# A change to a kernel

A Trainium2 kernel in raw Bass. Each change is traced through the code before it is run; then its result is given, and at the end why.

## The inputs

From the reference program:

~~~python
kernel_name = 'mk_decoder_postln_d1_seqx_r4_f8de18'
~~~

The reference program's inputs, by name, type and shape:

~~~text
x: float32 [8, 256, 256]
ctx_1024: float32 [8, 256, 256]
L0_attn_qkv_w: float32 [256, 768]
L0_attn_c1: float32 []
L0_attn_c2: float32 []
L0_attn_conv1_w: float32 [4, 1, 3]
L0_attn_gn_g: float32 [4]
L0_attn_gn_b: float32 [4]
L0_attn_conv2_w: float32 [1, 4, 3]
L0_attn_conv2_b: float32 [1]
L0_attn_ch_w1: float32 [256, 64]
L0_attn_ch_b1: float32 [64]
L0_attn_ch_w2: float32 [64, 256]
L0_attn_ch_b2: float32 [256]
L0_attn_proj_w: float32 [256, 256]
L0_attn_proj_b: float32 [256]
L0_xattn_Wq: float32 [256, 256]
L0_xattn_Wk: float32 [256, 256]
L0_xattn_Wv: float32 [256, 256]
L0_xattn_Wo: float32 [256, 256]
L0_xattn_W1: float32 [256, 256]
L0_xattn_b1: float32 [256]
L0_xattn_W2: float32 [256, 256]
L0_xattn_b2: float32 [256]
L0_xattn_ln1_g: float32 [256]
L0_xattn_ln1_b: float32 [256]
L0_xattn_ln2_g: float32 [256]
L0_xattn_ln2_b: float32 [256]
L0_ffn_in_proj_w: float32 [768, 256]
L0_ffn_in_proj_b: float32 [768]
L0_ffn_out_proj_w: float32 [256, 256]
L0_ffn_out_proj_b: float32 [256]
L0_ffn_ln1_g: float32 [256]
L0_ffn_ln1_b: float32 [256]
L0_ffn_ln2_g: float32 [256]
L0_ffn_ln2_b: float32 [256]
L0_ffn_w_group: float32 [256, 4]
L0_ffn_b_group: float32 [4]
L0_ffn_w_expert: float32 [4, 256, 2]
L0_ffn_b_expert: float32 [4, 2]
L0_ffn_w1: float32 [8, 256, 512]
L0_ffn_b1: float32 [8, 512]
L0_ffn_w2: float32 [8, 512, 256]
L0_ffn_b2: float32 [8, 256]
~~~

## The kernel

This version passes the check below. Parts that the changes do not touch are left out, as marked.

~~~python
from contextlib import ExitStack
import concourse.bass as bass
from concourse import mybir
# ... lines 4 to 9 stand in the diff
P = 128
B, S, D = 8, 256, 256
T = S // P
C = D // P
NT = B * T
H, HD = 16, 16
HC = H // C
G, EPG = 4, 2
E = G * EPG
F = 512
FC = F // P
CH4 = 4
R = D // 4
EPS = 1e-5
PAIRS = B // 2
TILES = NT + E - 1
ROW = 2 * D
# ... lines 27 to 32 left out
MM = ALU.mult
AD = ALU.add
SU = ALU.subtract
def build(nc, I, out):
# ... lines 37 to 41 left out
    vT_d = scratch("vT_d", (B, P, C * S))
    xc_d = scratch("xc_d", (B * S, ROW))
    outer = ExitStack()
    with outer:
        def sbo(name, shape, dt=F32):
            return outer.enter_context(nc.sbuf_tensor(name, shape, dt))
        ident = sbo("ident", [P, P])
        logit = sbo("logit", [P, NT, 12])
        stat = sbo("stat", [P, NT, 5])
        wtok = sbo("wtok", [P, T, B])
        xsum = sbo("xsum", [P, C, B])
        chan = sbo("chan", [P, C, B])
        nhalf = sbo("nhalf", [P, NT])
        bank = [outer.enter_context(nc.psum_tensor(f"bank{i}", [P, 512], F32)) for i in range(4)]
# ... lines 56 to 59 left out
        w1 = sbo("w1", [P, E, C, F])
        b2 = sbo("b2", [P, E, D])
# ... lines 62 to 78 left out
        gate_stage(nc, I, sem, ident, nhalf, stat, xsum, chan, wtok, dw, ahead, pT, pD, pS, vT_d)
        next_stage()
        attention_stage(nc, I, sem, ident, nhalf, chan, wtok, logit, dw, w1, b2, ahead, pT, pD, pW,
# ... lines 82 to 84 left out
        moe_stage(nc, I, sem, ident, nhalf, logit, w1, b2, bank, xc_d, out)
        next_stage()
def halves(t):
    return t[:, :, :].rearrange("p a b -> p (a b)")
def plain(pe, out, left, right, start=True, stop=True):
    n = len(left)
    last = None
    for c in range(n):
        last = pe.matmul(out, left[c], right[c], start=(start and c == 0), stop=(stop and c == n - 1))
    return last
def product(pe, out, left, right, start=True, stop=True):
    n = len(left)
    last = None
# ... lines 98 to 101 left out
        last = pe.matmul(out, ll, rh, start=False, stop=(stop and c == n - 1))
    return last
class Chain:
    def __init__(self, eng, semaphore, per=0, i=0, base=0):
        self.eng, self.sem, self.per, self.i, self.base, self.n = eng, semaphore, per, i, base, 0
    def __call__(self, ins):
        self.n += 1
        ins.then_inc(self.sem, 1)
        self.eng.wait_ge(self.sem, self.i * self.per + self.base + self.n)
def gate_stage(nc, I, sem, ident, nhalf, stat, xsum, chan, wtok, dw, ahead, pT, pD, pS, vT_d):
    with ExitStack() as ctx:
        def sb(name, shape, dt=F32):
            return ctx.enter_context(nc.sbuf_tensor("g_" + name, shape, dt))
# ... lines 115 to 124 left out
        tick = sb("tick", [P, 1])
        prod = sb("prod", [P, T, D])
        c12 = sb("c12", [P, 2])
        gw = {n: sb(n, s) for n, s in dict(c1w=[32, 3], c2w=[32, 3], gg=[32, 1], gb=[32, 1], cb=[8, 1],
                                           w1=[P, C, R], b1=[R, 1], w2=[R, D], b2=[P, C]).items()}
# ... lines 130 to 144 left out
        def sems(names):
            return (sem("g_" + n) for n in names.split())
        w_in, small_in, w_hi, w_lo, mask0, masks = sems("w_in small_in w_hi w_lo mask0 masks")
# ... lines 148 to 150 left out
        x_in, x_tr, x_hi, x_lo = lane("x_in"), lane("x_tr"), lane("x_hi"), lane("x_lo")
# ... lines 152 to 154 left out
        arep_ok, a_tr, st_ok, gm_mm, dev_ok, gv_mm, var_ok, rstd_ok, y_ok, y_mm = sems(
# ... lines 156 to 158 left out
        pX = pS[2:4]
# ... lines 160 to 162 left out
        def _(sp):
            sp.dma_start(w[:, :, :], I["qkv"].rearrange("(c p) n -> p c n", p=P)).then_inc(w_in, 16)
            with sp.Fori(0, PAIRS) as i:
                for l in range(2):
                    sp.wait_ge(x_tr[l], i + 1)
                    sp.dma_start(x[l][:, :, :], I["x"][bass.ds(2 * i + l, 1), :, :].rearrange(
                        "b (t p) d -> p (b t) d", p=P)).then_inc(x_in[l], 16)
            sp.dma_start(c12[:, :], I["c12"].partition_broadcast(P)).then_inc(small_in, 16)
            for n in ("c1w", "c2w", "gg", "gb", "cb", "b1", "w2", "b2"):
                sp.dma_start(gw[n][:, :], I["g_" + n]).then_inc(small_in, 16)
            sp.dma_start(gw["w1"][:, :, :], I["g_w1"].rearrange("(c p) n -> p c n", p=P)).then_inc(small_in, 16)
            for n in ORDER:
                if n not in (W_O, W_OB):
                    sp.dma_start(dw[:, n, :, :], I["wall"][n].rearrange("(c p) n -> p c n", p=P)).then_inc(dw_in, 16)
# ... lines 177 to 183 left out
            for l in range(2):
                sp.dma_start(ahead["cin"][l][:, :, :], I["ctx"][l].rearrange("(t p) d -> p t d", p=P)).then_inc(ahead_in, 16)
                sp.dma_start(ahead["x"][l][:, :, :], I["x"][l].rearrange("(t p) d -> p t d", p=P)).then_inc(ahead_in, 16)
            sp.dma_start(ahead["pos"][:, :, :], I["pe"].rearrange("(t p) d -> p t d", p=P)).then_inc(ahead_in, 16)
            sp.dma_start(ahead["rows"][:, :, :], I["rows"][0:11].rearrange("r d -> (r d)").partition_broadcast(P)
                         ).then_inc(ahead_in, 16)
            sp.dma_start(ahead["bfeat"][:, :, :], I["bfeat"]).then_inc(ahead_in, 16)
            sp.dma_start(chunk[:, :], I["chunk"]).then_inc(chunk_in, 16)
            sp.dma_start(ahead["part"][:, :], I["part"]).then_inc(ahead_in, 16)
            sp.dma_start(ahead["brow"][:, :], I["br"].partition_broadcast(P)).then_inc(ahead_in, 16)
            sp.dma_start(ahead["wr"][:, :, :], I["wr"].rearrange("(c p) n -> p c n", p=P)).then_inc(ahead_in, 16)
# ... lines 195 to 198 left out
        def _(pool):
# ... lines 200 to 205 left out
            pool.affine_select(out=ident[:, :], in_=ident[:, :], compare_op=ALU.not_equal, fill=1.0, base=0,
                               pattern=[[-1, P]], channel_multiplier=1).then_inc(masks, 1)
            pm = pairm[:, :].rearrange("p (g c) -> p g c", c=2)
            pool.affine_select(out=pm, in_=pm, compare_op=ALU.is_ge, fill=0.0, base=0,
                               pattern=[[-2, 16], [0, 2]], channel_multiplier=1).then_inc(masks, 1)
            for m in (selb, selq):
                pool.affine_select(out=m[:, :], in_=m[:, :], compare_op=ALU.is_ge, fill=0.0, base=0,
                                   pattern=[[-CH4, B]], channel_multiplier=1).then_inc(masks, 1)
            pool.wait_ge(masks, 4)
            pool.affine_select(out=pm, in_=pm, compare_op=ALU.is_ge, fill=0.0, base=1,
                               pattern=[[2, 16], [0, 2]], channel_multiplier=-1).then_inc(masks, 1)
            for m in (selb, selq):
                pool.affine_select(out=m[:, :], in_=m[:, :], compare_op=ALU.is_ge, fill=0.0, base=CH4 - 1,
                                   pattern=[[CH4, B]], channel_multiplier=-1).then_inc(masks, 1)
# ... lines 220 to 222 left out
        def _(pe):
# ... lines 224 to 290 left out
        def _(act):
# ... lines 292 to 324 left out
        def _(dve):
# ... lines 326 to 395 left out
            step(dve.tensor_scalar(hid0[:, :], pS[2][0:R, 0:B], 1.0 / S, gw["b1"][:, 0:1], MM, AD))
# ... lines 397 to 399 left out
            w1, w2 = gw["c1w"], gw["c2w"]
# ... lines 401 to 425 left out
                last = dve.tensor_scalar(ze[0][:, c, :], pS[3][:, c * B:(c + 1) * B], gw["b2"][:, c:c + 1], None, AD)
# ... lines 427 to 496 left out
def attention_stage(nc, I, sem, ident, nhalf, chan, wtok, logit, dw, w1, b2, ahead, pT, pD, pW,
                    vT_d, xc_d):
    with ExitStack() as ctx:
        def sb(name, shape, dt=F32):
            return ctx.enter_context(nc.sbuf_tensor("a_" + name, shape, dt))
        def both(name, shape, dt=F32):
            return [sb(f"{name}{l}", shape, dt) for l in range(2)]
        cin, x, pos, rows, brow, bfeat, chunk_r, part, wr = (
# ... lines 505 to 517 left out
        var, rstd = both("var", [P, T]), both("rstd", [P, T])
        tick = sb("tick", [P, 1])
        def one(name):
            return sem("a_" + name)
# ... lines 522 to 531 left out
        rs_ok = lane("rs_ok", 5)
# ... lines 533 to 585 left out
        def _(sp):
# ... lines 587 to 665 left out
        def _(pool):
            opened(pool, cin_ok, xb_ok, rs_ok, q_ok, x1b_ok, x2b_ok, x4b_ok, x4f_ok)
            ones = Chain(pool, ones_ok)
# ... lines 669 to 722 left out
        def _(pe):
# ... lines 724 to 732 left out
            def warm(bank, n):
                for _ in range(n):
                    pe.matmul(bank[:, 0:S], ident[:, :], dw[:, W_K, 0, :], start=True, stop=True)
# ... lines 736 to 740 left out
            def bias(n, bank):
# ... lines 742 to 937 left out
        def _(act):
# ... lines 939 to 974 left out
            def first(i, l, n):
                if n == 1:
# ... lines 977 to 981 left out
                    for c in range(C):
                        last_ = act.activation(thv[l][:, c, :], vT[l][:, c, :], ACT.Copy,
                                               scale=chan[:, c, 2 * i + l:2 * i + l + 1])
# ... lines 985 to 1000 left out
            def middle(i, l, n):
# ... lines 1002 to 1009 left out
                elif n == 10:
                    act.wait_ge(mm_w1[l].s, mm_w1[l].at(i, 0))
                    act.activation(halves(th[l]), pD[l][:, :], ACT.Relu).then_inc(hi_r[l].s, 1)
# ... lines 1013 to 1031 left out
        def _(dve):
# ... lines 1033 to 1068 left out
            def scaled(i, l, k, y, done, bias=None, out=None):
                dve.wait_ge(rs_ok[l].s, rs_ok[l].at(i, k))
# ... lines 1071 to 1081 left out
            def attention(i, l, a, beside):
                beside(0)
                for r in range(ROUNDS):
                    jj, t = divmod(r, T)
                    dve.wait_ge(s1.s, s1.at(i, number(l, a) + r))
                    dve.tensor_reduce(nmax[l][:, t, :].rearrange("p (h c q e) -> p h q c e", h=HALVES, c=C, q=2)[
                                          :, jj // 2, jj % 2, :, :],
                                      pW[r % 2][:, :].rearrange("p (c e s) -> p c e s", c=C, e=2),
                                      AX.X, ALU.max, negate=True).then_inc(mx.s, 1)
# ... lines 1091 to 1098 left out
            def maxima_lo(i, l, a, h):
                dve.wait_ge(mx_hi[l].s, mx_hi[l].at(i, 2 * a + h))
                dve.tensor_tensor(mrow[:, h, 1, :], pT[l][0:HC, h * S:(h + 1) * S],
                                  mrow[:, h, 0, :].bitcast(F32), SU).then_inc(mx_lo[l].s, 1)
# ... lines 1103 to 1137 left out
            def middle(i, l, n):
# ... lines 1139 to 1142 left out
                elif n == 5:
                    scaled(i, l, 1, x2, ln1, bias=R_XB1)
# ... lines 1145 to 1158 left out
                elif n == 26:
                    dve.wait_ge(mm_v[l].s, mm_v[l].at(i, 1))
                    dve.tensor_tensor(va[l][:, :, :, 0:HD],
                                      pD[l][:, :].rearrange("p (t h d) -> p t h d", t=T, h=H),
                                      rows[:, R_BV, :].rearrange("p (h d) -> p h d", h=H).unsqueeze(1
                                          ).to_broadcast([P, T, H, HD]), AD).then_inc(va_b[l].s, 1)
            def last(i, l, n):
                if n == 4:
                    dve.wait_ge(mm_o[l].s, mm_o[l].at(i, 1))
                    normed(i, l, pD, R_FG1, cen_o, 1)
                elif n == 5:
                    scaled(i, l, 4, x2, ln1, bias=R_FB1)
                elif n == 9:
                    dve.wait_ge(mm_r[l].s, mm_r[l].at(i, 0))
                    dve.tensor_tensor(logit[:, (2 * i + l) * T:(2 * i + l + 1) * T, :],
                                      pD[l][:, 0:T * 12].rearrange("p (t n) -> p t n", t=T),
                                      brow[:, :].unsqueeze(1).to_broadcast([P, T, 12]), AD).then_inc(lg_ok[l].s, 1)
            walk(dve, AT_DVE, attention, own, tail, first, middle, last)
XB, UB = 11, 4
AHEAD = 8
def moe_stage(nc, I, sem, ident, nhalf, logit, w1, b2, bank, xc_d, out):
    with ExitStack() as ctx:
        def sb(name, shape, dt=F32):
            return ctx.enter_context(nc.sbuf_tensor("m_" + name, shape, dt))
# ... lines 1183 to 1235 stand in the diff
            if c >= 0:
# ... lines 1237 to 1304 stand in the diff
                    done(pe, xT_ok, c)
                    for k in range(C):
                        last = pe.transpose(pX[l][:, k * P:(k + 1) * P], xs[(c + 2) % XB][:, k * P:(k + 1) * P], ident[:, :])
# ... lines 1308 to 1336 stand in the diff
            act.wait_ge(g_in, 1)
# ... lines 1338 to 1470 stand in the diff
                done(dve, z_ok, c - 2)
                dve.tensor_tensor(y[c % 2][:, :], pY[c % 2][:, 0:D], b2[:, bass.ds(e, 1), :].rearrange("p o f -> p (o f)"), AD
                                  ).then_inc(y_ok, 1)
            def first_b(c):
                done(dve, y_ok, c)
                done(dve, c_ok, c - 2)
                dve.scalar_tensor_tensor(z[c % 2][:, :], y[c % 2][:, :], gates[:, c:c + 1], xs[c % XB][:, 0:D],
                                         MM, AD).then_inc(z_ok, 1)
            def first_c(c):
                done(dve, z_ok, c)
                dve.bn_stats(bn1[c % 2][:, :], z[c % 2][:, :]).then_inc(s1_ok, 1)
            def first_d(c):
                done(dve, s1_ok, c)
# ... lines 1484 to 1497 stand in the diff
                dve.bn_stats(bn2[c % 2][:, :], u[c % UB][:, :]).then_inc(s2_ok, 1)
            def second_c(c):
                done(dve, s2_ok, c)
# ... lines 1501 to 1514 stand in the diff
                if there(c - 3):
                    shift(c - 3)
                if there(c - 1):
                    first_a(c - 1)
                if there(c - 2):
                    second_c(c - 2)
                if there(c - 1):
                    first_b(c - 1)
                if there(c - 2):
                    second_d(c - 2)
                if there(c - 1):
                    first_c(c - 1)
                    first_d(c - 1)
                    first_e(c - 1)
def layouts(inputs):
    import numpy as np
# ... lines 1531 to 1534 left out
    a["g_c1w"] = np.tile(g["L0_attn_conv1_w"].reshape(CH4, 3), (B, 1))
    a["g_c2w"] = np.tile(g["L0_attn_conv2_w"].reshape(CH4, 3), (B, 1))
    a["g_gg"] = np.tile(g["L0_attn_gn_g"].reshape(CH4, 1), (B, 1))
    a["g_gb"] = np.tile(g["L0_attn_gn_b"].reshape(CH4, 1), (B, 1))
    a["g_cb"] = np.tile(g["L0_attn_conv2_b"].reshape(1, 1), (B, 1))
# ... lines 1540 to 1551 left out
    a["wr"] = np.concatenate([f_("w_group"), f_("w_expert").transpose(1, 0, 2).reshape(D, E)], 1)
    a["br"] = np.concatenate([f_("b_group"), f_("b_expert").reshape(E)])
    a["bfeat"] = np.stack([x_("b1"), by_head(bi[0:D]), by_head(bi[D:2 * D])], 1).reshape(C, P, 3).transpose(0, 2, 1)
    a["bfeat"] = np.concatenate([a["bfeat"]] * 2)
    a["chunk"] = np.tile(np.repeat(np.eye(C, dtype=np.float32), S, axis=1), (2, 1))
    a["part"] = np.repeat(np.eye(2, dtype=np.float32), C, axis=0)
    a["rows"] = np.stack([g["L0_attn_proj_b"], x_("b2"), bi[2 * D:], f_("out_proj_b"), x_("ln1_g"), x_("ln1_b"),
                          x_("ln2_g"), x_("ln2_b"), f_("ln1_g"), f_("ln1_b"), f_("ln2_b"), f_("ln2_g")])
    a["w1"], a["b1"], a["w2"], a["b2"] = f_("w1"), f_("b1"), f_("w2"), f_("b2")
    a["cst"] = np.concatenate([P * np.arange(NT), np.arange(TILES)]).astype(np.float32)
    pos = np.arange(S, dtype=np.float32)[:, None]
# ... lines 1563 to 1568 left out
def kernel(**inputs):
# ... lines 1570 to 1572 left out
    arrays, I = {}, {}
    for name, a in layouts(inputs).items():
        arrays[f"in_{name}_dram"] = a
        I[name] = nc.dram_tensor(f"in_{name}_dram", a.shape, mybir.dt.from_np(a.dtype), kind="ExternalInput").ap()
# ... lines 1577 to 1580 left out
~~~

## The check

Each version is built for the chip and then run in the instruction-level simulator with its race detector on. The run must end, and the outputs must be finite and agree with the reference within bounds. A version can fail by a data race, a semaphore race, a deadlock, NaN or inf, wrong values, a read of memory that it has not written, or a refusal by the build. The simulator fills memory that was never written with NaN and refuses most reads of bytes that still belong to an earlier tile.

## Change 1, to the kernel above

~~~diff
--- before.py
+++ after.py
@@ -4,6 +4,7 @@
 F32 = mybir.dt.float32
 F32R = mybir.dt.float32r
 I32 = mybir.dt.int32
+BF16 = mybir.dt.bfloat16
 ALU = mybir.AluOpType
 ACT = mybir.ActivationFunctionType
 AX = mybir.AxisListType
@@ -1183,53 +1184,64 @@
         def some(n, name, shape, dt=F32):
             return [sb(f"{name}{l}", shape, dt) for l in range(n)]
         w2 = sb("w2", [P, E, FC, D])
-        b1 = sb("b1", [P, E, F])
-        past = sb("past", [P, NT, TILES + 1])
-        want = sb("want", [P, NT, 3, TILES])
-        place = sb("place", [P, NT, P])
-        line = sb("line", [P, P])
-        gate = sb("gate", [P, NT])
-        gates = sb("gates", [P, TILES])
-        free = sb("free", [P, TILES])
+        b1r = sb("b1r", [E * FC, P])
+        b1T = sb("b1T", [P, E, FC])
         gain = sb("gain", [P, D])
         cst = sb("cst", [P, NT + TILES])
-        low, ones = sb("low", [P, P]), sb("ones", [P, P])
-        gl, gx, gp, raw, ohg = (sb(n, [P, NT, G]) for n in "gl gx gp raw ohg".split())
-        el, ee, ep, pick = (sb(n, [P, NT, G, EPG]) for n in "el ee ep pick".split())
-        esel, ohe = sb("esel", [P, NT, EPG]), sb("ohe", [P, NT, EPG])
-        r16 = some(6, "r", [P, NT])
-        em, es = sb("em", [P, NT, G]), sb("es", [P, NT, G])
-        oh = sb("oh", [P, NT, E])
-        cum = some(2, "cum", [P, NT, E])
-        rank = sb("rank", [P, NT, E])
+        ones, nup = sb("ones", [P, P], BF16), sb("nup", [P, P], BF16)
+        weight = sb("weight", [P, E])
+        keep = sb("keep", [P, E, NT])
+        one9 = sb("one9", [P, E + 1])
+        floor = sb("floor", [P, TILES])
+        line, pnum = sb("line", [P, P]), sb("pnum", [P, 2])
+        gmax, emax = sb("gmax", [P, NT]), sb("emax", [P, NT, G])
+        raw, rawe = sb("raw", [P, NT, G]), sb("rawe", [P, NT, E])
+        key, key2, kmax = sb("key", [P, NT, E]), sb("key2", [P, NT, E]), sb("kmax", [P, NT])
+        oh = sb("oh", [P, NT, E], BF16)
+        cum, rank, rank2 = sb("cum", [P, E, NT]), sb("rank", [P, E, NT]), sb("rank2", [P, E, NT])
         cmp_n = sb("cmp_n", [P, E, NT])
-        ntile = some(4, "ntile", [P, E])
-        start = sb("start", [P, E])
-        cmp_t = sb("cmp_t", [P, TILES, E])
-        texp = sb("texp", [P, TILES])
-        texp_i = sb("texp_i", [P, TILES], I32)
-        after, token = sb("after", [P, 1]), sb("token", [P, NT])
+        ntile, edge = sb("ntile", [P, E + 1]), sb("edge", [P, E + 1])
+        pos, tile1, slot = sb("pos", [P, NT]), sb("tile1", [P, NT]), sb("slot", [P, NT])
+        past = sb("past", [P, NT, TILES + 1])
+        want = sb("want", [P, NT, 3, TILES], BF16)
+        place = sb("place", [P, NT, P], BF16)
+        cmp_t, texp, texp_i = sb("cmp_t", [P, TILES, E]), sb("texp", [P, TILES]), sb("texp_i", [P, TILES], I32)
         ids, oids = sb("ids", [P, TILES], I32), sb("oids", [P, TILES], I32)
+        idf, free = sb("idf", [P, TILES]), sb("free", [P, TILES])
+        gl, gx, gs = sb("gl", [P, NT, G]), sb("gx", [P, NT, G]), sb("gs", [P, NT])
+        el, ee, es = sb("el", [P, NT, G, EPG]), sb("ee", [P, NT, G, EPG]), sb("es", [P, NT, G])
+        esel, et, gate = sb("esel", [P, NT, E]), some(2, "et", [P, NT]), sb("gate", [P, NT])
+        wantg = sb("wantg", [P, NT, TILES])
+        place32 = sb("place32", [P, NT, P])
+        gates = sb("gates", [P, TILES])
         xs = some(XB, "xs", [P, ROW])
-        xT, hb, hT = some(2, "xT", [P, C, P]), some(2, "hb", [P, F]), some(2, "hT", [P, FC, P])
+        xT, hT = some(2, "xT", [P, C, P]), some(2, "hT", [P, FC, P])
+        w1t = some(2, "w1t", [P, C, F])
         y, z, u, o = some(2, "y", [P, D]), some(2, "z", [P, D]), some(UB, "u", [P, D]), some(2, "o", [P, D])
         bn1, bn2 = some(2, "bn1", [P, 6]), some(2, "bn2", [P, 6])
         mv1, mv2 = some(2, "mv1", [P, 2]), some(UB, "mv2", [P, 2])
-        var1, var2 = some(2, "var1", [P, 1]), some(UB, "var2", [P, 1])
-        rstd1, rstd2, mr = some(2, "rstd1", [P, 1]), some(UB, "rstd2", [P, 1]), some(UB, "mr", [P, 1])
-        tick = sb("tick", [P, 1])
+        var, rstd, mr = some(UB, "var", [P, 2]), some(UB, "rstd", [P, 2]), some(UB, "mr", [P, 1])
         def one(name):
             return sem("m_" + name)
-        w_in, b_in, c_in, m0, masks, cst_in = (one(n) for n in "w_in b_in c_in m0 masks cst_in".split())
-        g_in, g_ex, e_in, e_ex, oh_ok, cnt_mm, line_mm, want_ok, place_ok, id_mm, id_ok, oid_ok, tab_ok, rch = (
-            one(n) for n in "g_in g_ex e_in e_ex oh_ok cnt_mm line_mm want_ok place_ok id_mm id_ok oid_ok tab_ok rch".split())
+        w_in, b_in, c_in, cst_in, m0, weight_ok, masks, keep_ok = (
+            one(n) for n in "w_in b_in c_in cst_in m0 weight_ok masks keep_ok".split())
+        gmax_ok, emax_ok, raw_ok, rawe_ok, key_ok, key2_ok, kmax_ok, oh_ok = (
+            one(n) for n in "gmax_ok emax_ok raw_ok rawe_ok key_ok key2_ok kmax_ok oh_ok".split())
+        g_in, g_ex, e_in, e_ex, gs_ok, es_ok, line_mm, cnt_mm, b1_tr, b1_ok = (
+            one(n) for n in "g_in g_ex e_in e_ex gs_ok es_ok line_mm cnt_mm b1_tr b1_ok".split())
+        cum_ok, cmp_ok, rank_ok, ntile_ok, edge_ok, rank2_ok, pos_ok, past_ok, tile_ok, slot_ok = (
+            one(n) for n in "cum_ok cmp_ok rank_ok ntile_ok edge_ok rank2_ok pos_ok past_ok tile_ok slot_ok".split())
+        pnum_ok, floor_ok, line_ok, want_ok, wantp_ok, wantn_ok, place_ok, place32_ok = (
+            one(n) for n in "pnum_ok floor_ok line_ok want_ok wantp_ok wantn_ok place_ok place32_ok".split())
+        id_mm, id_ok, oid_ok, tab_ok, gate_ok, wantg_ok, gate_mm, gates_ok, tch, gch = (
+            one(n) for n in "id_mm id_ok oid_ok tab_ok gate_ok wantg_ok gate_mm gates_ok tch gch".split())
         xs_in = [one(f"xs_in{b}") for b in range(XB)]
         out_w = [one(f"out_w{l}") for l in range(2)]
-        x_tr, h_mm, h_tr, y_mm, xT_ok, hb_ok, hT_ok, o_ok, rs1_ok, rs2_ok = (
-            one(n) for n in "x_tr h_mm h_tr y_mm xT_ok hb_ok hT_ok o_ok rs1_ok rs2_ok".split())
+        x_tr, h_mm, y_mm, xT_ok, w1_ok, hT_ok, o_ok, rs_ok = (
+            one(n) for n in "x_tr h_mm y_mm xT_ok w1_ok hT_ok o_ok rs_ok".split())
         y_ok, z_ok, s1_ok, a1_ok, c_ok, var1_ok, u_ok, s2_ok, a2_ok, var2_ok, mr_ok = (
             one(n) for n in "y_ok z_ok s1_ok a1_ok c_ok var1_ok u_ok s2_ok a2_ok var2_ok mr_ok".split())
-        pX, pH, pHT, pY = bank[0:2], bank[2:4], bank[4:6], bank[6:8]
+        pX, pH, pG, pY = bank[0:2], bank[2:4], bank[4:6], bank[6:8]
         def there(c):
             return 0 <= c < TILES
         def done(eng, semaphore, c):
@@ -1237,68 +1249,97 @@
                 eng.wait_ge(semaphore, c + 1)
         def expert(eng, c):
             return eng.value_load(texp_i[0:1, c:c + 1], min_val=0, max_val=E - 1)
+        def flat(t):
+            return t[:, :, :].rearrange("p a b -> p (a b)")
         block = ctx.enter_context(nc.Block())
         @block.sync
         def _(sp):
             sp.dma_start(cst[:, :], I["cst"].partition_broadcast(P)).then_inc(cst_in, 16)
-            sp.dma_start(b1[:, :, :], I["b1"].partition_broadcast(P)).then_inc(b_in, 16)
-            sp.dma_start(w2[:, :, :, :], I["w2"].rearrange("e (c p) f -> p e c f", p=P)).then_inc(w_in, 16)
+            sp.dma_start(b1r[:, :], I["b1"].rearrange("e (m p) -> (e m) p", p=P)).then_inc(b_in, 16)
+            for e in range(E):
+                sp.dma_start(w2[:, e, :, :], I["w2"][e].rearrange("(c p) f -> p c f", p=P)).then_inc(w_in, 16)
             for l in range(2):
                 sp.wait_ge(out_w[l], 16 * ((TILES + 1 - l) // 2))
         @block.gpsimd
         def _(pool):
-            pool.memset(low[:, :], 1.0).then_inc(m0, 1)
+            for e in range(E):
+                last = pool.memset(weight[:, e:e + 1], float(E - e))
+            last.then_inc(weight_ok, 1)
             pool.memset(ones[:, :], 1.0).then_inc(m0, 1)
-            pool.wait_ge(m0, 2)
-            pool.affine_select(out=low[:, :], in_=low[:, :], compare_op=ALU.is_ge, fill=0.0, base=-1,
-                               pattern=[[1, P]], channel_multiplier=-1).then_inc(masks, 1)
+            pool.memset(nup[:, :], -1.0).then_inc(m0, 1)
+            pool.memset(keep[:, :, :], 1.0).then_inc(m0, 1)
+            pool.memset(one9[:, :], 1.0).then_inc(m0, 1)
+            pool.memset(ntile[:, 0:1], 0.0).then_inc(m0, 1)
+            pool.memset(past[:, :, TILES:TILES + 1], 0.0).then_inc(m0, 1)
+            pool.wait_ge(m0, 6)
+            pool.affine_select(out=nup[:, :], in_=nup[:, :], compare_op=ALU.is_ge, fill=0.0, base=0,
+                               pattern=[[-1, P]], channel_multiplier=1).then_inc(masks, 1)
+            pool.memset(keep[:, :, 0:1], 0.0).then_inc(keep_ok, 1)
             def gather(c):
                 done(pool, u_ok, c - XB)
                 pool.indirect_dma_start(out=xs[c % XB][:, :], out_offset=None, in_=xc_d,
                                         in_offset=bass.IndirectOffsetOnAxis(ap=ids[:, c:c + 1], axis=0)
                                         ).then_inc(xs_in[c % XB], 16)
+            def powers(c):
+                a, b = (0 if there(c) else 1), (2 if there(c - 1) else 1)
+                if there(c):
+                    done(pool, var1_ok, c)
+                if there(c - 1):
+                    done(pool, var2_ok, c - 1)
+                done(pool, o_ok, c - 1 - UB)
+                pool.tensor_tensor(rstd[c % UB][:, a:b], var[c % UB][:, a:b], nhalf[:, a:b], ALU.pow).then_inc(rs_ok, 1)
             pool.wait_ge(id_ok, 1)
             for c in range(AHEAD):
                 gather(c)
             flat_out = out.rearrange("b s d -> (b s) d")
-            for c in range(TILES + 4):
+            for c in range(TILES + 2):
                 if there(c + AHEAD):
                     gather(c + AHEAD)
-                if there(c):
-                    done(pool, var1_ok, c)
-                    pool.tensor_tensor(rstd1[c % 2][:, :], var1[c % 2][:, :], nhalf[:, 0:1], ALU.pow).then_inc(rs1_ok, 1)
-                if there(c - 1):
-                    done(pool, var2_ok, c - 1)
-                    done(pool, o_ok, c - 1 - UB)
-                    pool.tensor_tensor(rstd2[(c - 1) % UB][:, :], var2[(c - 1) % UB][:, :], nhalf[:, 0:1], ALU.pow
-                                       ).then_inc(rs2_ok, 1)
-                if there(c - 3):
-                    if c == 3:
+                if c <= TILES:
+                    powers(c)
+                if there(c - 2):
+                    if c == 2:
                         pool.wait_ge(oid_ok, 1)
-                    done(pool, o_ok, c - 3)
+                    done(pool, o_ok, c - 2)
                     pool.indirect_dma_start(out=flat_out, out_offset=bass.IndirectOffsetOnAxis(
-                                                ap=oids[:, c - 3:c - 2], axis=0),
-                                            in_=o[(c - 3) % 2][:, :], in_offset=None, bounds_check=B * S - 1,
-                                            oob_is_err=False).then_inc(out_w[(c - 3) % 2], 16)
+                                                ap=oids[:, c - 2:c - 1], axis=0),
+                                            in_=o[c % 2][:, :], in_offset=None, bounds_check=B * S - 1,
+                                            oob_is_err=False).then_inc(out_w[c % 2], 16)
         @block.tensor
         def _(pe):
-            pe.wait_ge(m0, 2)
+            def warm(n):
+                for _ in range(n):
+                    pe.matmul(pY[1][:, 0:D], ident[:, :], b2[:, 0, :], start=True, stop=True)
+            warm(6)
+            pe.wait_ge(m0, 6)
             pe.wait_ge(masks, 1)
-            pe.matmul(bank[5][:, 0:P], ones[:, :], low[:, :], start=True, stop=True).then_inc(line_mm, 1)
+            pe.matmul(pG[1][:, 0:P], ones[:, :], nup[:, :], start=True, stop=True).then_inc(line_mm, 1)
+            pe.wait_ge(b_in, 16)
+            pe.transpose(pH[0][:, 0:E * FC], b1r[:, :], ident[0:E * FC, 0:E * FC]).then_inc(b1_tr, 1)
             pe.wait_ge(oh_ok, 1)
-            flat = oh[:, :, :].rearrange("p n e -> p (n e)")
-            pe.matmul(bank[6][:, 0:NT * E], low[:, :], flat, start=True, stop=True)
-            pe.matmul(bank[7][:, 0:NT * E], ones[:, :], flat, start=True, stop=True).then_inc(cnt_mm, 1)
-            pe.wait_ge(want_ok, 3)
+            by_expert = oh[:, :, :].rearrange("p n e -> p e n")
+            pe.matmul(pY[0][:, 0:NT * E].rearrange("p (e n) -> p e n", e=E), ones[:, :], by_expert, start=True, stop=True)
+            pe.matmul(pG[0][:, 0:NT * E].rearrange("p (e n) -> p e n", e=E), nup[:, :], by_expert, start=True, stop=True
+                      ).then_inc(cnt_mm, 1)
+            warm(10)
+            pe.wait_ge(want_ok, 1)
+            pe.wait_ge(wantp_ok, 1)
+            pe.wait_ge(wantn_ok, 1)
             for n in range(NT):
                 if n % 4 == 0:
                     pe.wait_ge(place_ok, n // 4 + 1)
-                last = pe.matmul(bank[0][:, 0:3 * TILES], place[:, n, :], want[:, n, :, :].rearrange("p k c -> p (k c)"),
+                last = pe.matmul(pX[0][:, 0:3 * TILES], place[:, n, :], want[:, n, :, :].rearrange("p k c -> p (k c)"),
                                  start=(n == 0), stop=(n == NT - 1))
             last.then_inc(id_mm, 1)
+            pe.wait_ge(wantg_ok, 1)
+            pe.wait_ge(place32_ok, 1)
+            for n in range(NT):
+                last = pe.matmul(pG[1][:, 0:TILES], place32[:, n, :], wantg[:, n, :], start=(n == 0), stop=(n == NT - 1))
+            last.then_inc(gate_mm, 1)
             pe.wait_ge(tab_ok, 1)
             pe.wait_ge(oid_ok, 1)
-            for c in range(-2, TILES + 1):
+            pe.wait_ge(b1_ok, 1)
+            for c in range(-2, TILES):
                 if there(c + 2):
                     l = c % 2
                     pe.wait_ge(xs_in[(c + 2) % XB], 16 * ((c + 2) // XB + 1))
@@ -1308,29 +1349,22 @@
                     last.then_inc(x_tr, 1)
                 if there(c + 1):
                     l = (c + 1) % 2
-                    e = expert(pe, c + 1)
-                    done(pe, hb_ok, c - 1)
+                    done(pe, hT_ok, c - 1)
                     done(pe, xT_ok, c + 1)
-                    plain(pe, pH[l][:, :], [xT[l][:, k, :] for k in range(C)],
-                          [w1[:, bass.ds(e, 1), k, :].rearrange("p o f -> p (o f)") for k in range(C)]
-                          ).then_inc(h_mm, 1)
-                if there(c - 1):
-                    l = (c - 1) % 2
-                    e = expert(pe, c - 1)
-                    done(pe, y_ok, c - 3)
-                    done(pe, hT_ok, c - 1)
-                    if c == 1:
-                        pe.wait_ge(w_in, 16)
+                    done(pe, w1_ok, c + 1)
+                    for m in range(FC):
+                        plain(pe, pH[l][:, m * P:(m + 1) * P], [w1t[l][:, k, m * P:(m + 1) * P] for k in range(C)],
+                              [xT[l][:, k, :] for k in range(C)]).then_inc(h_mm, 1)
+                if there(c):
+                    l = c % 2
+                    e = expert(pe, c)
+                    done(pe, y_ok, c - 2)
+                    done(pe, hT_ok, c)
+                    if c == 0:
+                        pe.wait_ge(w_in, 16 * E)
                     plain(pe, pY[l][:, 0:D], [hT[l][:, k, :] for k in range(FC)],
                           [w2[:, bass.ds(e, 1), k, :].rearrange("p o f -> p (o f)") for k in range(FC)]
                           ).then_inc(y_mm, 1)
-                if there(c):
-                    l = c % 2
-                    done(pe, hb_ok, c)
-                    done(pe, hT_ok, c - 2)
-                    for k in range(FC):
-                        last = pe.transpose(pHT[l][:, k * P:(k + 1) * P], hb[l][:, k * P:(k + 1) * P], ident[:, :])
-                    last.then_inc(h_tr, 1)
         @block.scalar
         def _(act):
             act.dma_start(gain[:, :], I["rows"][R_FG2].partition_broadcast(P)).then_inc(c_in, 16)
@@ -1338,133 +1372,147 @@
             act.activation(gx[:, :, :], gl[:, :, :], ACT.Exp).then_inc(g_ex, 1)
             act.wait_ge(e_in, 1)
             act.activation(ee[:, :, :, :], el[:, :, :, :], ACT.Exp).then_inc(e_ex, 1)
-            for c in range(-2, TILES + 4):
+            act.wait_ge(b1_tr, 1)
+            act.activation(flat(b1T), pH[0][:, 0:E * FC], ACT.Copy).then_inc(b1_ok, 1)
+            act.wait_ge(want_ok, 1)
+            act.wait_ge(pnum_ok, 2)
+            act.activation(want[:, :, 0, :], want[:, :, 2, :], ACT.Copy, scale=pnum[:, 1:2]).then_inc(wantp_ok, 1)
+            act.wait_ge(place_ok, 4)
+            act.activation(flat(place32), flat(place), ACT.Copy).then_inc(place32_ok, 1)
+            act.wait_ge(tab_ok, 1)
+            e = {}
+            for c in range(2):
+                e[c] = expert(act, c)
+                act.activation(halves(w1t[c]), w1[:, bass.ds(e[c], 1), :, :].rearrange("p o c f -> p (o c f)"), ACT.Copy
+                               ).then_inc(w1_ok, 1)
+            for c in range(-2, TILES + 2):
                 if there(c + 2):
                     l = c % 2
                     done(act, x_tr, c + 2)
-                    done(act, h_mm, c)
+                    done(act, h_mm, 4 * c + 3)
                     act.activation(halves(xT[l]), pX[l][:, 0:D], ACT.Copy).then_inc(xT_ok, 1)
-                if there(c):
-                    l = c % 2
-                    done(act, h_tr, c)
-                    done(act, y_mm, c - 2)
-                    act.activation(halves(hT[l]), pHT[l][:, :], ACT.Relu).then_inc(hT_ok, 1)
-                if there(c - 3):
-                    k = c - 3
+                if c >= 0 and there(c + 2):
+                    e[c % 2] = expert(act, c + 2)
+                    act.activation(halves(w1t[l]), w1[:, bass.ds(e[c % 2], 1), :, :].rearrange("p o c f -> p (o c f)"),
+                                   ACT.Copy).then_inc(w1_ok, 1)
+                if there(c - 2):
+                    k = c - 2
                     done(act, mr_ok, k)
                     if k >= 2:
                         act.wait_ge(out_w[k % 2], 16 * (k // 2))
-                    act.activation(o[k % 2][:, :], u[k % UB][:, :], ACT.Identity, scale=rstd2[k % UB][:, 0:1],
+                    act.activation(o[k % 2][:, :], u[k % UB][:, :], ACT.Identity, scale=rstd[(k + 1) % UB][:, 1:2],
                                    bias=mr[k % UB][:, 0:1]).then_inc(o_ok, 1)
+                if there(c + 1):
+                    l = (c + 1) % 2
+                    done(act, y_mm, c - 1)
+                    for m in range(FC):
+                        done(act, h_mm, 4 * (c + 1) + m)
+                        last = act.activation(hT[l][:, m, :], pH[l][:, m * P:(m + 1) * P], ACT.Relu,
+                                              bias=b1T[:, bass.ds(e[l], 1), m:m + 1].rearrange("p o m -> p (o m)"))
+                    last.then_inc(hT_ok, 1)
         @block.vector
         def _(dve):
-            step = Chain(dve, rch)
-            def flat(t):
-                return t[:, :, :].rearrange("p a b -> p (a b)")
             lg = logit[:, :, 0:G]
             le = logit[:, :, G:G + E].rearrange("p n (g e) -> p n g e", g=G)
-            step(dve.tensor_reduce(r16[0][:, :], lg, AX.X, ALU.max))
-            dve.tensor_tensor(gl[:, :, :], lg, r16[0][:, :].unsqueeze(2).to_broadcast([P, NT, G]), SU).then_inc(g_in, 1)
-            step(dve.tensor_reduce(em[:, :, :], le, AX.X, ALU.max))
-            dve.tensor_tensor(el[:, :, :, :], le, em[:, :, :].unsqueeze(3).to_broadcast([P, NT, G, EPG]), SU
+            by_group = lambda t: t[:, :, :].rearrange("p n (g e) -> p n g e", g=G)
+            dve.tensor_reduce(gmax[:, :], lg, AX.X, ALU.max).then_inc(gmax_ok, 1)
+            dve.tensor_reduce(emax[:, :, :], le, AX.X, ALU.max).then_inc(emax_ok, 1)
+            dve.wait_ge(emax_ok, 1)
+            dve.tensor_tensor(by_group(rawe), le, emax[:, :, :].unsqueeze(3).to_broadcast([P, NT, G, EPG]), ALU.is_ge
+                              ).then_inc(rawe_ok, 1)
+            dve.wait_ge(gmax_ok, 1)
+            dve.tensor_tensor(raw[:, :, :], lg, gmax[:, :].unsqueeze(2).to_broadcast([P, NT, G]), ALU.is_ge
+                              ).then_inc(raw_ok, 1)
+            dve.wait_ge(weight_ok, 1)
+            dve.wait_ge(rawe_ok, 1)
+            dve.tensor_tensor(key[:, :, :], rawe[:, :, :], weight[:, :].unsqueeze(1).to_broadcast([P, NT, E]), MM
+                              ).then_inc(key_ok, 1)
+            dve.tensor_tensor(gl[:, :, :], lg, gmax[:, :].unsqueeze(2).to_broadcast([P, NT, G]), SU).then_inc(g_in, 1)
+            dve.wait_ge(raw_ok, 1)
+            dve.wait_ge(key_ok, 1)
+            dve.tensor_tensor(by_group(key2), by_group(key), raw[:, :, :].unsqueeze(3).to_broadcast([P, NT, G, EPG]), MM
+                              ).then_inc(key2_ok, 1)
+            dve.tensor_tensor(el[:, :, :, :], le, emax[:, :, :].unsqueeze(3).to_broadcast([P, NT, G, EPG]), SU
                               ).then_inc(e_in, 1)
+            dve.wait_ge(key2_ok, 1)
+            dve.tensor_reduce(kmax[:, :], key2[:, :, :], AX.X, ALU.max).then_inc(kmax_ok, 1)
+            dve.wait_ge(kmax_ok, 1)
+            dve.tensor_tensor(oh[:, :, :], key2[:, :, :], kmax[:, :].unsqueeze(2).to_broadcast([P, NT, E]), ALU.is_equal
+                              ).then_inc(oh_ok, 1)
+            dve.wait_ge(masks, 1)
+            dve.tensor_reduce(pnum[:, 0:1], nup[:, :], AX.X, AD, negate=True).then_inc(pnum_ok, 1)
+            dve.wait_ge(cst_in, 16)
+            dve.tensor_scalar(floor[:, :], cst[:, NT:], float(P), None, MM).then_inc(floor_ok, 1)
+            dve.wait_ge(pnum_ok, 1)
+            dve.tensor_scalar(pnum[:, 1:2], pnum[:, 0:1], -1.0, None, AD).then_inc(pnum_ok, 1)
+            dve.wait_ge(line_mm, 1)
+            dve.tensor_copy(line[:, :], pG[1][:, 0:P]).then_inc(line_ok, 1)
+            dve.wait_ge(cnt_mm, 1)
+            dve.wait_ge(keep_ok, 1)
+            dve.tensor_tensor_scan(flat(cum), flat(keep), pY[0][:, 0:NT * E], 0.0, MM, AD).then_inc(cum_ok, 1)
+            dve.wait_ge(cum_ok, 1)
+            dve.tensor_tensor(cmp_n[:, :, :], cum[:, :, NT - 1:NT].to_broadcast([P, E, NT]),
+                              cst[:, 0:NT].unsqueeze(1).to_broadcast([P, E, NT]), ALU.is_gt).then_inc(cmp_ok, 1)
+            dve.tensor_tensor(flat(rank), flat(cum), pG[0][:, 0:NT * E], AD).then_inc(rank_ok, 1)
+            dve.wait_ge(cmp_ok, 1)
+            dve.tensor_reduce(ntile[:, 1:E + 1], cmp_n[:, :, :], AX.X, AD).then_inc(ntile_ok, 1)
+            dve.wait_ge(m0, 6)
+            dve.wait_ge(ntile_ok, 1)
+            dve.tensor_tensor_scan(edge[:, :], one9[:, :], ntile[:, :], 0.0, MM, AD).then_inc(edge_ok, 1)
+            dve.wait_ge(rank_ok, 1)
+            dve.wait_ge(edge_ok, 1)
+            dve.scalar_tensor_tensor(rank2[:, :, :], edge[:, 0:E].unsqueeze(2).to_broadcast([P, E, NT]), float(P),
+                                     rank[:, :, :], MM, AD).then_inc(rank2_ok, 1)
+            dve.wait_ge(rank2_ok, 1)
+            dve.tensor_tensor(rank[:, :, :], rank2[:, :, :], oh[:, :, :].rearrange("p n e -> p e n"), MM).then_inc(rank_ok, 1)
+            dve.wait_ge(rank_ok, 2)
+            dve.tensor_reduce(pos[:, :], rank[:, :, :].rearrange("p e n -> p n e"), AX.X, AD).then_inc(pos_ok, 1)
+            dve.wait_ge(floor_ok, 1)
+            dve.wait_ge(pos_ok, 1)
+            over = past[:, :, 0:TILES]
+            dve.tensor_tensor(over, pos[:, :].unsqueeze(2).to_broadcast([P, NT, TILES]),
+                              floor[:, :].unsqueeze(1).to_broadcast([P, NT, TILES]), ALU.is_ge).then_inc(past_ok, 1)
+            dve.wait_ge(past_ok, 1)
+            dve.tensor_tensor(want[:, :, 2, :], over, past[:, :, 1:], SU).then_inc(want_ok, 1)
+            dve.tensor_reduce(tile1[:, :], over, AX.X, AD).then_inc(tile_ok, 1)
+            dve.wait_ge(want_ok, 1)
+            dve.tensor_tensor(want[:, :, 1, :], want[:, :, 2, :], cst[:, 0:NT].unsqueeze(2).to_broadcast([P, NT, TILES]), MM
+                              ).then_inc(wantn_ok, 1)
+            dve.wait_ge(tile_ok, 1)
+            dve.scalar_tensor_tensor(slot[:, :], tile1[:, :], -float(P), pos[:, :], MM, AD).then_inc(slot_ok, 1)
+            dve.wait_ge(line_ok, 1)
+            dve.wait_ge(slot_ok, 1)
+            for n in range(0, NT, 4):
+                dve.tensor_tensor(place[:, n:n + 4, :], line[:, :].unsqueeze(1).to_broadcast([P, 4, P]),
+                                  slot[:, n:n + 4].unsqueeze(2).to_broadcast([P, 4, P]), ALU.is_equal).then_inc(place_ok, 1)
+            step = Chain(dve, tch)
+            step(dve.tensor_tensor(cmp_t[:, :, :], cst[:, NT:].unsqueeze(2).to_broadcast([P, TILES, E]),
+                                   edge[:, 1:].unsqueeze(1).to_broadcast([P, TILES, E]), ALU.is_ge))
+            step(dve.tensor_reduce(texp[:, :], cmp_t[:, :, :], AX.X, AD))
+            dve.tensor_scalar(texp_i[:, :], texp[:, :], float(E - 1), None, ALU.min).then_inc(tab_ok, 1)
+            dve.wait_ge(id_mm, 1)
+            dve.tensor_tensor(ids[:, :], pX[0][:, 0:TILES], pX[0][:, TILES:2 * TILES], AD).then_inc(id_ok, 1)
+            step = Chain(dve, gch)
             dve.wait_ge(g_ex, 1)
-            step(dve.tensor_reduce(r16[1][:, :], gx[:, :, :], AX.X, AD))
-            step(dve.reciprocal(r16[2][:, :], r16[1][:, :]))
-            step(dve.tensor_tensor(gp[:, :, :], gx[:, :, :], r16[2][:, :].unsqueeze(2).to_broadcast([P, NT, G]), MM))
-            step(dve.tensor_reduce(r16[3][:, :], gp[:, :, :], AX.X, ALU.max))
-            step(dve.tensor_tensor(raw[:, :, :], gp[:, :, :], r16[3][:, :].unsqueeze(2).to_broadcast([P, NT, G]),
-                                   ALU.is_ge))
-            def col(t, j):
-                return t[:, :, j:j + 1].rearrange("p n o -> p (n o)")
-            step(dve.tensor_copy(col(ohg, 0), col(raw, 0)))
-            step(dve.tensor_scalar(r16[4][:, :], col(raw, 0), -1.0, 1.0, MM, AD))
-            for j in range(1, G):
-                step(dve.tensor_tensor(col(ohg, j), col(raw, j), r16[4][:, :], MM))
-                step(dve.tensor_tensor(r16[4][:, :], r16[4][:, :], col(ohg, j), SU))
+            dve.tensor_reduce(gs[:, :], gx[:, :, :], AX.X, AD).then_inc(gs_ok, 1)
             dve.wait_ge(e_ex, 1)
             step(dve.tensor_reduce(es[:, :, :], ee[:, :, :, :], AX.X, AD))
-            step(dve.reciprocal(flat(em), flat(es)))
-            step(dve.tensor_tensor(ep[:, :, :, :], ee[:, :, :, :],
-                                   em[:, :, :].unsqueeze(3).to_broadcast([P, NT, G, EPG]), MM))
-            step(dve.tensor_tensor(pick[:, :, :, :], ep[:, :, :, :],
-                                   ohg[:, :, :].unsqueeze(3).to_broadcast([P, NT, G, EPG]), MM))
-            step(dve.tensor_reduce(esel[:, :, :], pick[:, :, :, :].rearrange("p n g e -> p n e g"), AX.X, AD))
-            step(dve.tensor_reduce(r16[5][:, :], esel[:, :, :], AX.X, ALU.max))
-            step(dve.tensor_tensor(col(ohe, 0), col(esel, 0), col(esel, 1), ALU.is_ge))
-            step(dve.tensor_scalar(col(ohe, 1), col(ohe, 0), -1.0, 1.0, MM, AD))
-            step(dve.tensor_tensor(gate[:, :], r16[3][:, :], r16[5][:, :], MM))
-            dve.tensor_tensor(oh[:, :, :].rearrange("p n (g e) -> p n g e", g=G),
-                              ohg[:, :, :].unsqueeze(3).to_broadcast([P, NT, G, EPG]),
-                              ohe[:, :, :].unsqueeze(2).to_broadcast([P, NT, G, EPG]), MM).then_inc(oh_ok, 1)
-            dve.wait_ge(masks, 1)
-            dve.wait_ge(cst_in, 16)
-            step(dve.tensor_reduce(after[:, :], low[:, :], AX.X, AD))
-            step(dve.tensor_scalar(token[:, :], cst[:, 0:NT], after[:, 0:1], float(P - 1), SU, AD))
-            dve.memset(past[:, :, TILES:TILES + 1], 0.0)
-            dve.wait_ge(line_mm, 1)
-            step(dve.tensor_scalar(line[:, :], bank[5][:, 0:P], -float(P), None, AD))
-            dve.wait_ge(cnt_mm, 1)
-            step(dve.tensor_copy(flat(cum[0]), bank[7][:, 0:NT * E]))
-            src, shift = 0, 1
-            while shift < NT:
-                a, b_ = cum[src], cum[1 - src]
-                step(dve.tensor_copy(b_[:, 0:shift, :], a[:, 0:shift, :]))
-                step(dve.tensor_tensor(b_[:, shift:, :], a[:, shift:, :], a[:, 0:NT - shift, :], AD))
-                src, shift = 1 - src, 2 * shift
-            total = cum[src]
-            step(dve.tensor_tensor(flat(rank), bank[6][:, 0:NT * E], flat(total), AD))
-            step(dve.tensor_tensor(flat(rank), bank[7][:, 0:NT * E], flat(rank), SU))
-            dve.wait_ge(cst_in, 16)
-            step(dve.tensor_tensor(cmp_n[:, :, :], total[:, NT - 1, :].unsqueeze(2).to_broadcast([P, E, NT]),
-                                   cst[:, 0:NT].unsqueeze(1).to_broadcast([P, E, NT]), ALU.is_gt))
-            step(dve.tensor_reduce(ntile[0][:, :], cmp_n[:, :, :], AX.X, AD))
-            src, shift = 1, 1
-            step(dve.tensor_copy(ntile[1][:, :], ntile[0][:, :]))
-            while shift < E:
-                a, b_ = ntile[src], ntile[3 - src]
-                step(dve.tensor_copy(b_[:, 0:shift], a[:, 0:shift]))
-                step(dve.tensor_tensor(b_[:, shift:], a[:, shift:], a[:, 0:E - shift], AD))
-                src, shift = 3 - src, 2 * shift
-            ends = ntile[src]
-            step(dve.tensor_tensor(ntile[3][:, :], ends[:, :], ntile[0][:, :], SU))
-            step(dve.tensor_scalar(start[:, :], ntile[3][:, :], float(P), None, MM))
-            step(dve.tensor_tensor(rank[:, :, :], start[:, :].unsqueeze(1).to_broadcast([P, NT, E]), rank[:, :, :], SU))
-            step(dve.tensor_tensor(rank[:, :, :], rank[:, :, :], oh[:, :, :], MM))
-            step(dve.tensor_reduce(r16[0][:, :], rank[:, :, :], AX.X, AD))
-            over = past[:, :, 0:TILES]
-            step(dve.tensor_scalar(r16[1][:, :], r16[0][:, :], 1.0 / P, None, MM))
-            step(dve.tensor_tensor(over, r16[1][:, :].unsqueeze(2).to_broadcast([P, NT, TILES]),
-                                   cst[:, NT:].unsqueeze(1).to_broadcast([P, NT, TILES]), ALU.is_ge))
-            step(dve.tensor_reduce(r16[2][:, :], over, AX.X, AD))
-            step(dve.scalar_tensor_tensor(r16[4][:, :], r16[2][:, :], -float(P), r16[0][:, :], MM, AD))
-            dve.tensor_tensor(want[:, :, 2, :], over, past[:, :, 1:], SU).then_inc(want_ok, 1)
-            dve.wait_ge(want_ok, 1)
-            for k, what in enumerate((token, gate)):
-                dve.tensor_tensor(want[:, :, k, :], want[:, :, 2, :], what[:, :].unsqueeze(2).to_broadcast([P, NT, TILES]), MM
-                                  ).then_inc(want_ok, 1)
-            for n in range(0, NT, 4):
-                dve.tensor_tensor(place[:, n:n + 4, :], line[:, :].unsqueeze(1).to_broadcast([P, 4, P]),
-                                  r16[4][:, n:n + 4].unsqueeze(2).to_broadcast([P, 4, P]), ALU.is_equal).then_inc(place_ok, 1)
-            step(dve.tensor_tensor(cmp_t[:, :, :], cst[:, NT:].unsqueeze(2).to_broadcast([P, TILES, E]),
-                                   ends[:, :].unsqueeze(1).to_broadcast([P, TILES, E]), ALU.is_ge))
-            step(dve.tensor_reduce(texp[:, :], cmp_t[:, :, :], AX.X, AD))
-            step(dve.tensor_scalar(texp[:, :], texp[:, :], float(E - 1), None, ALU.min))
-            dve.tensor_copy(texp_i[:, :], texp[:, :]).then_inc(tab_ok, 1)
+            step(dve.tensor_tensor(by_group(esel), by_group(oh), es[:, :, :].unsqueeze(3).to_broadcast([P, NT, G, EPG]), MM))
+            step(dve.tensor_reduce(et[0][:, :], esel[:, :, :], AX.X, AD))
+            dve.wait_ge(gs_ok, 1)
+            step(dve.tensor_tensor(et[1][:, :], et[0][:, :], gs[:, :], MM))
+            dve.reciprocal(gate[:, :], et[1][:, :]).then_inc(gate_ok, 1)
+            dve.wait_ge(gate_ok, 1)
+            dve.tensor_tensor(wantg[:, :, :], want[:, :, 2, :], gate[:, :].unsqueeze(2).to_broadcast([P, NT, TILES]), MM
+                              ).then_inc(wantg_ok, 1)
+            step(dve.tensor_tensor(idf[:, :], pX[0][:, 0:TILES], pX[0][:, TILES:2 * TILES], AD))
+            step(dve.tensor_scalar(free[:, :], pX[0][:, 2 * TILES:3 * TILES], -float(B * S), float(B * S), MM, AD))
+            dve.tensor_tensor(oids[:, :], free[:, :], idf[:, :], AD).then_inc(oid_ok, 1)
+            dve.wait_ge(gate_mm, 1)
+            dve.tensor_copy(gates[:, :], pG[1][:, 0:TILES]).then_inc(gates_ok, 1)
+            dve.wait_ge(gates_ok, 1)
             dve.wait_ge(tab_ok, 1)
-            dve.wait_ge(id_mm, 1)
-            dve.tensor_copy(ids[:, :], bank[0][:, 0:TILES]).then_inc(id_ok, 1)
-            step(dve.tensor_scalar(free[:, :], bank[0][:, 2 * TILES:3 * TILES], -float(B * S), float(B * S), MM, AD))
-            step(dve.tensor_copy(gates[:, :], bank[0][:, TILES:2 * TILES]))
-            dve.tensor_tensor(oids[:, :], free[:, :], bank[0][:, 0:TILES], AD).then_inc(oid_ok, 1)
-            dve.wait_ge(b_in, 16)
             dve.wait_ge(c_in, 16)
-            def inner(c):
-                e = expert(dve, c)
-                done(dve, h_mm, c)
-                done(dve, h_tr, c - 2)
-                dve.tensor_tensor(hb[c % 2][:, :], pH[c % 2][:, :], b1[:, bass.ds(e, 1), :].rearrange("p o f -> p (o f)"), AD
-                                  ).then_inc(hb_ok, 1)
             def first_a(c):
                 e = expert(dve, c)
                 done(dve, y_mm, c)
@@ -1484,14 +1532,14 @@
                 dve.bn_aggr(mv1[c % 2][:, :], bn1[c % 2][:, :]).then_inc(a1_ok, 1)
             def first_e(c):
                 done(dve, a1_ok, c)
-                dve.tensor_scalar(var1[c % 2][:, :], mv1[c % 2][:, 1:2], EPS, None, AD).then_inc(var1_ok, 1)
+                dve.tensor_scalar(var[c % UB][:, 0:1], mv1[c % 2][:, 1:2], EPS, None, AD).then_inc(var1_ok, 1)
                 dve.scalar_tensor_tensor(z[c % 2][:, :], z[c % 2][:, :], mv1[c % 2][:, 0:1], gain[:, :], SU, MM
                                          ).then_inc(c_ok, 1)
             def second_a(c):
-                done(dve, rs1_ok, c)
+                done(dve, rs_ok, c)
                 done(dve, c_ok, c)
                 done(dve, o_ok, c - UB)
-                dve.scalar_tensor_tensor(u[c % UB][:, :], z[c % 2][:, :], rstd1[c % 2][:, 0:1], xs[c % XB][:, D:ROW],
+                dve.scalar_tensor_tensor(u[c % UB][:, :], z[c % 2][:, :], rstd[c % UB][:, 0:1], xs[c % XB][:, D:ROW],
                                          MM, AD).then_inc(u_ok, 1)
             def second_b(c):
                 done(dve, u_ok, c)
@@ -1501,14 +1549,12 @@
                 dve.bn_aggr(mv2[c % UB][:, :], bn2[c % 2][:, :]).then_inc(a2_ok, 1)
             def second_d(c):
                 done(dve, a2_ok, c)
-                dve.tensor_scalar(var2[c % UB][:, :], mv2[c % UB][:, 1:2], EPS, None, AD).then_inc(var2_ok, 1)
+                dve.tensor_scalar(var[(c + 1) % UB][:, 1:2], mv2[c % UB][:, 1:2], EPS, None, AD).then_inc(var2_ok, 1)
             def shift(c):
-                done(dve, rs2_ok, c)
-                dve.scalar_tensor_tensor(mr[c % UB][:, :], mv2[c % UB][:, 0:1], -1.0, rstd2[c % UB][:, :], MM, MM
+                done(dve, rs_ok, c + 1)
+                dve.scalar_tensor_tensor(mr[c % UB][:, :], mv2[c % UB][:, 0:1], -1.0, rstd[(c + 1) % UB][:, 1:2], MM, MM
                                          ).then_inc(mr_ok, 1)
-            for c in range(-1, TILES + 3):
-                if there(c + 1):
-                    inner(c + 1)
+            for c in range(1, TILES + 3):
                 if there(c - 2):
                     second_a(c - 2)
                     second_b(c - 2)
~~~

### Trace

1. Hunks in diff order.
- `BF16` is added.
- Tiles: `b1` becomes `b1r`/`b1T`; `hb` goes; `w1t`, `nup`, `weight`, `keep`, `place32`, `wantg` are new; `want`, `place`, `oh`, `ones` become bf16; `var`, `rstd` become [P,2] rings of UB=4. Semaphores are renamed. `pHT` becomes `pG` (banks 4,5).
- SP: `b1r` load, eight `w2` loads.
- Pool: memsets, masks, `powers`, output scatter one trip earlier.
- PE: `warm`, b1 transpose, counts, id and gate matmuls, FC=4 hidden groups per tile.
- ACT: `b1T`, `want[...,0]`, `place32`, `w1t`, `hT` with bias per m.
- DVE: routing rewritten, `inner` removed, loop starts at 1.

2. Masks and routing values. `nup[p,i]` keeps -1 where p-i >= 0. `line` = column sum = -(128-i) = i-128. `pnum[:,0:1]` = p+1, then `pnum[:,1:2]` = p. `tile1` counts floors not above pos, so it is floor(pos/128)+1, and `slot` = pos mod 128 - 128, which matches `line`. The `nup` product gives minus the count at p >= m; added to the inclusive `cum`, this gives the number strictly before. `keep` zeroes the scan at n=0 of each expert. Values agree.

3. Does bf16 lose an index? `want[...,0]` is at most 127, and `want[...,1]` is at most 15*128=1920, which is 15 times a power of two. Both are exact in 8 significant bits, and the sums are in fp32 PSUM. Gate weights go through fp32 `wantg` and `place32`. Closed.

4. Gate: the maximum of each softmax has numerator exp(0)=1, so `gate` = 1/(es*gs). One-hot: weights 8..1 break ties towards the first, as before. Closed.

5. Startup counts. `m0` gets ones, nup, keep, one9, ntile, past = 6, and the waits say 6. `keep[:,:,0:1]` is rewritten after that wait and signals `keep_ok`, which the scan awaits. `w_in`: 8*16 = 16*E. `pnum_ok` reaches 2 and ACT waits 2. `place_ok` reaches 4. `place32` waits 4 and `wantg_ok` follows the gate chain. `want_ok`, `wantp_ok`, `wantn_ok` are each awaited by PE. Closed.

6. New operand pair: `dve.tensor_tensor(ids[:, :], pX[0][:, 0:TILES], pX[0][:, TILES:2 * TILES], AD)`. Both tensor inputs are in PSUM; the `idf` line repeats this. The Trainium skill's PSUM page says VectorE may take at most one tensor input from PSUM, the second being read as zeros without an error. On the chip this would drop the 128*n part of the ids. Whether the builder refuses it or the simulator models it is not shown. It is a genuine fault by that rule, but the manner of reporting is uncertain.

7. Bank reuse before the loop. Bank 5: `line` copied before `slot` and `place`, hence before the gate matmuls. Bank 2: b1 transpose read by ACT, `b1_ok` awaited by PE before tile 0. Bank 0: `ids`, `idf`, `free` precede `oid_ok` on the chained DVE, awaited by PE. `warm` writes bank 7 while DVE reads 6 and 4. Closed.

8. Ring of `rstd`. `powers(0)`: columns 0:1. `powers(1)`: 0:2 of slot 1, needing var1 of 1 and var2 of 0, and `second_d(0)` writes `var[1][:,1:2]`. At c=10, slot 2 waits `o_ok` for tile 5, whose `o` read `rstd[6%4]`=slot 2. At c=23, column 1:2 only, and `shift(22)` waits `rs_ok` 24; 24 increments exist (c=0..23). DVE trip c=2 runs `second_a(0)`, which needs only `powers(0)`. No cycle.

9. `w1t` and `xT` reuse. ACT trip c waits `done(act, h_mm, 4 * c + 3)`: c=-2 gives -5 and c=-1 gives -1, both skipped; c=0 waits 4, all groups of tile 0; c=20 waits 84, tile 20's last. Then `xT[l]` and `w1t[l]` are overwritten for c+2. The dictionary `e` keeps the other parity for `hT` of c+1. Closed.

10. Hidden product against its reader. PE: `for m in range(FC): plain(pe, pH[l][:, m * P:(m + 1) * P], ...).then_inc(h_mm, 1)`. The waits `hT_ok`, `xT_ok`, `w1_ok` stand before the loop and none inside. ACT: `done(act, h_mm, 4 * (c + 1) + m)` and then an activation reading `pH[l][:, m * P:(m + 1) * P]`.
- `pH[l]` is one [P,512] fp32 tile, 2 KiB, one bank: 2 or 3. Slices of m are 512 bytes each in that same bank, over all 128 partitions.
- Tile 0: m=0 lands, `h_mm`=1, ACT passes and reads bank 2 columns 0..127. PE proceeds straight into m=1, columns 128..255 of bank 2.
- Tile 11: m=0 raises `h_mm` to 45, ACT reads bank 3 while PE writes m=1. Tile 22: `h_mm`=89, bank 2, same.

11. Does disjointness of columns save it? The PSUM page states that a TensorE write and a ScalarE read on one bank and one 32-partition quadrant collide even at disjoint columns, and that guarding is by bank and quadrant. The later m groups have no order against ACT's read of m=0; `hT_ok` only protects the next use of the bank two tiles later. The old code signalled once after the whole product (`h_mm` per tile) and read the bank after that, so this pattern is new. Nothing printed closes it.

12. Does the bias cause trouble? `b1T[:, bass.ds(e[l], 1), m:m + 1]` is [P,1] in SBUF, written before `b1_ok` by ACT, with waits on later semaphores between. `hT[l]` reuse waits `y_mm` c-1. The output scatter `o[c % 2]` equals (c-2)%2, and `out_w` totals 12 and 11 match the final wait. Fine.

13. Weighing. Data paths, counts and rings hold up. Two faults remain: two PSUM inputs in one VectorE instruction, whose reporting is uncertain, and the TensorE write beside the ScalarE read in one bank, met at tile 0 and unordered in every tile. The second is expected to be reported first by the race detector, unless the build refuses the first. The forecast is a PSUM bank conflict.

Verdict before the run: it fails with a data race (chance of passing: 17 in 100).

### Result

The version was refused by the build.

~~~text
AssertionError: tensor_tensor: in0 and in1 cannot both be in PSUM; an instruction reads at most one non-scalar input from PSUM (copy one to SBUF first)
  line 1624, in kernel: build(nc, I, out)
  line 86, in build: moe_stage(nc, I, sem, ident, nhalf, logit, w1, b2, bank, xc_d, out)
  line 1413, in moe_stage: @block.vector
  line 1494, in _: dve.tensor_tensor(ids[:, :], pX[0][:, 0:TILES], pX[0][:, TILES:2 * TILES], AD).then_inc(id_ok, 1)
~~~

## Trying a fix

Step 6 found it: line 1494 is the `ids` add, whose `in0` and `in1` are both slices of `pX[0]`. Its `idf` twin would be refused next. One PSUM slice must reach SBUF first; summing once in `idf` serves both places.

~~~diff
--- before.py
+++ after.py
@@ -1492,5 +1492,7 @@
             dve.tensor_scalar(texp_i[:, :], texp[:, :], float(E - 1), None, ALU.min).then_inc(tab_ok, 1)
             dve.wait_ge(id_mm, 1)
-            dve.tensor_tensor(ids[:, :], pX[0][:, 0:TILES], pX[0][:, TILES:2 * TILES], AD).then_inc(id_ok, 1)
+            step(dve.tensor_copy(idf[:, :], pX[0][:, TILES:2 * TILES]))
+            step(dve.tensor_tensor(idf[:, :], pX[0][:, 0:TILES], idf[:, :], AD))
+            dve.tensor_copy(ids[:, :], idf[:, :]).then_inc(id_ok, 1)
             step = Chain(dve, gch)
             dve.wait_ge(g_ex, 1)
@@ -1506,5 +1508,4 @@
             dve.tensor_tensor(wantg[:, :, :], want[:, :, 2, :], gate[:, :].unsqueeze(2).to_broadcast([P, NT, TILES]), MM
                               ).then_inc(wantg_ok, 1)
-            step(dve.tensor_tensor(idf[:, :], pX[0][:, 0:TILES], pX[0][:, TILES:2 * TILES], AD))
             step(dve.tensor_scalar(free[:, :], pX[0][:, 2 * TILES:3 * TILES], -float(B * S), float(B * S), MM, AD))
             dve.tensor_tensor(oids[:, :], free[:, :], idf[:, :], AD).then_inc(oid_ok, 1)
~~~

Each add now has one PSUM input, and `Chain` on `tch` waits for the copy and the sum before either is read. `tch` rises to 4 with no other printed waiter; no tile is added, and `id_ok` still counts 1. The refusal should go. The main risk is the fault it hid in step 10: TensorE writes the next slice of `pH[l]` while ScalarE reads the same bank. That keeps the odds near even. Chance of passing: 54 in 100.

The patched version failed with a data race.

~~~text
PsumBankConflict: PSUM bank conflict (core 0): Activation READ(bank2) and the earlier PE WRITE(bank2) both use PSUM bank 2, partitions 0-31, and nothing orders them: the earlier instruction is PE instruction #2756 and engine Activation is only synchronized with PE instructions through #2750. Two engines may not access one 2048-byte PSUM bank within the same 32-partition quadrant at the same time, reads included and whether or not their bytes overlap (here partitions 0-127 on PE and 0-127 on Activation): the bank is one single-ported RAM per partition and the hardware does not arbitrate. On trn2 the NEFF runs to completion and NRT reports TRAINIUM_NC_ERROR_TYPE_PSUM_COLLISION (NRT_EXEC_COMPLETED_WITH_ERR, code 1004), a colliding read can return corrupted data and a colliding Activation or DVE write is mostly dropped; measured for every pairing of a PE write, an Activation read or write and a DVE read or write in one block, clean across quadrants and across banks. Order the two with a semaphore wait, or put them on different banks. (neuron-cc's scheduler fences such pairs, in a pass co
~~~

### A second try, on top of the first

The first fault is gone: the build accepts the PSUM operands, and the fault that the refusal hid now shows. Steps 10 and 11 found it. Bank 2 is `pH[0]`, and the read is ScalarE's `Relu` on it. A `plain` over C=2 halves is two matmuls, so the distance from PE #2750, through which `Activation` is synchronized, to #2756 is three groups. That likely spans from the end of m=0 to the end of m=3. The change set this off by raising `h_mm` per group and letting ScalarE start at `4 * (c + 1) + m`, while later groups still write the bank. The repair must hold the first read of a tile until its fourth group ends, count `4 * (c + 1) + 4`. One wait before the reader's loop supplies that for both banks; `hT_ok` already guards their reuse.

~~~diff
--- before.py
+++ after.py
@@ -1406,6 +1406,6 @@
                     l = (c + 1) % 2
                     done(act, y_mm, c - 1)
+                    done(act, h_mm, 4 * (c + 1) + 3)
                     for m in range(FC):
-                        done(act, h_mm, 4 * (c + 1) + m)
                         last = act.activation(hT[l][:, m, :], pH[l][:, m * P:(m + 1) * P], ACT.Relu,
                                               bias=b1T[:, bass.ds(e[l], 1), m:m + 1].rearrange("p o m -> p (o m)"))
~~~

All four reads of `pH[l]` now follow all four products, and PE waits for `hT_ok` before reusing that bank. The wait asks for 4 at tile 0 and 92 at tile 22, exactly 4 * 23. PE has no wait inside its group loop, so no cycle arises; later increments follow the counted ones on PE. The other printed banks are signalled after whole products. What remains is an unseen fault in the rewritten routing, or wrong values. Chance of passing: 83 in 100.

The patched version passed the check.

The run confirms both repairs together, in the simulator and not on a chip. The wait cures the bank fault and gives up the overlap of ScalarE's first reads with the later products of a tile. The second try's "The repair must hold the first read of a tile until its fourth group ends" is too strong: its message also allows different banks. No other printed place needs mending.

## Why change 1 failed

A VectorE instruction may take at most one tensor input from PSUM, as the PSUM page of the Trainium skill states, and the build enforces it. Before the change, `dve.tensor_copy(ids[:, :], bank[0][:, 0:TILES])` read one finished slice, and `oids` paired PSUM with `free` in SBUF.

The second fault falls under the rule that PSUM is guarded by bank and quadrant, not by column. Before the change, `h_mm` rose once, after the whole product.

On a chip. The build refuses this version, so no program exists and nothing reaches a chip.

The trace in hindsight. Step 6 found the pair and the rule, but left open "Whether the builder refuses it". Step 13 then ranked the bank conflict first. The operand pair is fixed in the text on every schedule and can be rejected while the instruction is built, whereas a race can be reported only once a program exists. The check lists a refusal by the build among the failures, though it does not say which operands the build refuses. The printed code and the rule were enough to find the pair; that the build refuses it is shown by the run.

Steps 10 and 11 were right as well: once the operands were mended, the first try's run reported that very conflict. The patched version keeps four increments of `h_mm` per tile and waits for all of them before ScalarE's first read of `pH[l]`. The recounts in steps 8 and 9 hold.

To carry over. When a change gives a VectorE instruction two tensor inputs, check the memory of both: at most one may lie in PSUM. An operand pair that breaks the one-PSUM-input rule ranks ahead of any race, because the build meets it first. A race found behind it still needs its own repair: splitting one completion signal into several does not split the PSUM bank.
